# A change to a kernel

A Trainium2 kernel in Tile for eight cores. Each change is traced through the code before it is run; then its result is given, and at the end why.

## The inputs

From the reference program:

~~~python
kernel_name = 'mk_conv_attn_hybrid_d2_conv_nhwc128_r4_942bb1'
~~~

The reference program's inputs, by name, type and shape, before any split over the cores:

~~~text
x: bfloat16 [16, 56, 56, 32]
L0_conv_norm1_g: bfloat16 [32]
L0_conv_norm1_b: bfloat16 [32]
L0_conv_qkv_w: bfloat16 [96, 32]
L0_conv_qkv_b: bfloat16 [96]
L0_conv_out_w: bfloat16 [32, 32]
L0_conv_out_b: bfloat16 [32]
L0_conv_pe_table: bfloat16 [4, 169]
L0_conv_norm2_g: bfloat16 [32]
L0_conv_norm2_b: bfloat16 [32]
L0_conv_mlp_w1: bfloat16 [128, 32]
L0_conv_mlp_b1: bfloat16 [128]
L0_conv_mlp_w2: bfloat16 [32, 128]
L0_conv_mlp_b2: bfloat16 [32]
L1_attn_Wq: bfloat16 [32, 32]
L1_attn_bq: bfloat16 [32]
L1_attn_Wk: bfloat16 [32, 32]
L1_attn_bk: bfloat16 [32]
L1_attn_Wv: bfloat16 [32, 32]
L1_attn_bv: bfloat16 [32]
L1_ffn_gate_w: bfloat16 [16, 32]
L1_ffn_gate_b: bfloat16 [16]
L1_ffn_weight1: bfloat16 [16, 33, 128]
L1_ffn_weight2: bfloat16 [16, 129, 32]
~~~

## The kernel

This version passes the check below. Parts that the changes do not touch are left out, as marked.

~~~python
import numpy as np
import ml_dtypes
import concourse.bass as bass
from concourse import mybir
F = mybir.dt.float32
BF = mybir.dt.bfloat16
A = mybir.ActivationFunctionType
O = mybir.AluOpType
X = mybir.AxisListType.X
PSUM = bass.MemoryType.PSUM
NCORES = 8
D1 = 2
TURNS = '0s 1s0 0s 0s 01 0s1 0s11 01 0s1 s1 0s1 0s1 0s1 0s1 00s1 00s1 0s1 0s1 0s1 0s1 0s1 0s11 0s1 0s1'.split()
EN = mybir.EngineType
JOBS = ("xt", "ln1", "ln2", "gp1", "gp3", "vm0", "vm1", "qt")
ON_ACT = (("11111011", "11111011"), ("00000011", "00000011"))
BESIDE = ("", "")
MAN0 = {EN.PE, EN.Activation, EN.Pool}
GRP = [list(range(NCORES))]
def input_shard_spec():
    return {"x": (("core_a", "core_b", "hbm"), None, None, None)}
def _consts():
    cb = {}
    I32 = np.eye(32)
    C = I32 - 1.0 / 32
# ... lines 26 to 52 left out
    D = np.zeros((128, 32))
# ... lines 54 to 58 left out
    onec[31::32] = 1
    cb["onecol"] = np.repeat(onec, 2, axis=1)
    sb = np.zeros((128, 2, 128))
    sb[8, 0] = 1
    sb[10, 1] = 1
    cb["selb"] = sb.reshape(128, 256)
    bd64 = np.zeros((128, 4, 32))
    for j in range(4):
        bd64[16 * j : 16 * j + 16, j] = 1
    cb["bd64"] = bd64.reshape(128, 128)
    cf = {}
    cf["ident"] = np.eye(128)
    cf["avg4"] = np.kron(np.ones((4, 4)) / 4, I32)
    mh = np.zeros((128, 4))
    for p in range(128):
        mh[p, (p % 32) // 8] = 1
    cf["maskh"] = mh
    mj = np.zeros((128, 4))
    for p in range(128):
        mj[p, p // 32] = 1
    cf["maskj"] = mj
    hb = np.zeros((128, 32))
    hb[:32] = np.kron(np.eye(4), np.ones((8, 8)))
    cf["hblk"] = hb
    lm = np.zeros((128, 128))
    lm[16:64, :] = -1e30
    lm[0:16, 64:128] = -1e30
    cf["lmask"] = lm
    se = np.zeros((128, 64))
    se[:64] = np.kron(np.ones((4, 4)), np.eye(16))
    cf["sele"] = se
    j8 = np.zeros((128, 4, 8))
    for j in range(4):
        j8[16 * j : 16 * j + 16, j] = 1
    cf["jm8"] = j8.reshape(128, 32)
    return cb, cf
def _pack(d):
    off, o, arrs = {}, 0, []
    for k, v in d.items():
        off[k] = (o, v.shape[1])
        o += v.shape[1]
        arrs.append(v)
    return np.concatenate(arrs, axis=1), off
class K:
    pass
def load_consts(tc, ins, pool, k, _):
    nc = tc.nc
    cb, cf = _consts()
    cbv, cbo = _pack(cb)
    cfv, cfo = _pack(cf)
    cbd = nc.inline_tensor(np.ascontiguousarray(cbv).astype(ml_dtypes.bfloat16), name="cpack_b")
    cfd = nc.inline_tensor(np.ascontiguousarray(cfv).astype(np.float32), name="cpack_f")
    cbt = pool.tile([128, cbv.shape[1]], BF, name="cbt")
    cft = pool.tile([128, cfv.shape[1]], F, name="cft")
    k.xr0 = load_x(tc, ins, pool, 0, (nc.sync, nc.scalar))
    nc.scalar.dma_start(out=cbt[:], in_=cbd[:, :])
    nc.sync.dma_start(out=cft[:], in_=cfd[:, :])
    k.b = {n: cbt[:, o : o + w] for n, (o, w) in cbo.items()}
    k.f = {n: cft[:, o : o + w] for n, (o, w) in cfo.items()}
    vr = pool.tile([11, 32], BF, name="vr")
    vr128 = pool.tile([12, 128], BF, name="vr128")
    P = "L0_conv_"
    def row(eng, dst, name, n=32):
        eng.dma_start(out=dst, in_=ins[name][:].rearrange("(a b) -> a b", b=n))
    def load(shape, src, name, eng=nc.scalar):
        t = pool.tile(shape, BF, name=name)
        eng.dma_start(out=t[:], in_=src)
        return t
    qkvw = load([96, 32], ins[P + "qkv_w"][:, :], "qkvw", nc.sync)
    row(nc.scalar, vr[0:1, :], P + "norm1_g")
    row(nc.sync, vr[1:2, :], P + "norm1_b")
    row(nc.scalar, vr[2:5, :], P + "qkv_b")
    row(nc.sync, vr[6:7, :], P + "norm2_g")
    row(nc.gpsimd, vr[5:6, :], P + "out_b")
    row(nc.gpsimd, vr[7:8, :], P + "norm2_b")
    row(nc.gpsimd, vr128[11:12, :], P + "mlp_b1", 128)
    row(nc.gpsimd, vr[8:9, :], P + "mlp_b2")
    row(nc.gpsimd, vr[9:10, :], "L1_attn_bq")
    row(nc.gpsimd, vr[10:11, :], "L1_attn_bv")
    tb = pool.tile([49, 4, 91], BF, name="tb")
    tab = ins[P + "pe_table"]
    for a in range(7):
        src = bass.AP(tab.tensor if hasattr(tab, "tensor") else tab, a, [[13, 7], [169, 4], [1, 85]])
        nc.sync.dma_start(out=tb[a * 7 : a * 7 + 7, :, 0:85], in_=src)
    wo = load([32, 32], ins[P + "out_w"][:, :], "wo", nc.sync)
    w1 = load([128, 32], ins[P + "mlp_w1"][:, :], "w1", nc.sync)
    w2 = load([32, 128], ins[P + "mlp_w2"][:, :], "w2", nc.sync)
    k.tabrow = pool.tile([128, 676], BF, name="tabrow")
    nc.sync.dma_start(out=k.tabrow[:], in_=bass.AP(tab.tensor if hasattr(tab, "tensor") else tab, 0, [[0, 128], [1, 676]]))
    def later():
        k.raw["aq"] = load([32, 32], ins["L1_attn_Wq"][:, :], "aq", nc.sync)
        k.raw["ak"] = load([32, 32], ins["L1_attn_Wk"][:, :], "ak", nc.sync)
        k.raw["av"] = load([32, 32], ins["L1_attn_Wv"][:, :], "av", nc.sync)
        k.raw["gw"] = load([16, 32], ins["L1_ffn_gate_w"][:, :], "gw", nc.sync)
        k.w1e = load([33, 16, 128], ins["L1_ffn_weight1"][:, :, :].rearrange("e d h -> d e h"), "w1e", nc.sync)
        k.w2e = load([128, 16, 32], ins["L1_ffn_weight2"][:, 0:128, :].rearrange("e h o -> h e o"), "w2e", nc.sync)
        b2e = pool.tile([64, 32], BF, name="b2e")
        for j in range(4):
            nc.sync.dma_start(out=b2e[16 * j : 16 * j + 16, :], in_=ins["L1_ffn_weight2"][:, 128, :])
        k.b2e = b2e
    k.later = later
    k.eps5 = pool.tile([128, 1], F, name="eps5")
    nc.vector.memset(k.eps5[:], 1e-5)
    k.mhalf = pool.tile([128, 16], F, name="mhalf")
    nc.vector.memset(k.mhalf[:], -0.5)
    k.expo = pool.tile([128, 8], F, name="expo")
    nc.vector.memset(k.expo[:, 0:4], 0.25)
    nc.vector.memset(k.expo[:, 4:8], 0.5)
    k.lims = pool.tile([128, 3], F, name="lims")
    for i, lim in enumerate((SAFE_QK / 1.02, SAFE, SAFE_T)):
        nc.vector.memset(k.lims[:, i : i + 1], 1.0 / lim)
    k.one32 = pool.tile([32, 128], F, name="one32")
    nc.vector.memset(k.one32[:], 1.0)
    k.pool_small = pool
    k.oneb = pool.tile([128, 128], BF, name="oneb")
    nc.vector.memset(k.oneb[:], 1.0)
    k.raw = dict(vr=vr, vr128=vr128, qkvw=qkvw, wo=wo, w1=w1, w2=w2, tb=tb)
    return k
SAFE = 76.0
SAFE_QK, SAFE_T = 68.0, 12.0
S32 = float(1.0 / np.sqrt(32.0))
def safe_scale(k, V, bound, name, safe):
    sc = k.pool_small.tile([128, 1], F, name=name)
    V.reciprocal(sc[:], bound)
    V.tensor_scalar(sc[:], sc[:], safe, 1.0, op0=O.mult, op1=O.min)
    return sc
def table_tile(k, pool, ps, V, T, lim):
    bt = pool.tile([113, 4, 7, 7], BF, name="bt")
    pf = ps.tile([128, 512], F, name="wpf", tag="b")
    T.matmul(pf[:, 0:196], k.b["sel49"][0:49, :], k.bt1[:].rearrange("p h t r -> p (h t r)"), start=True, stop=True)
    V.tensor_scalar(bt[:].rearrange("p h t r -> p (h t r)"), pf[0:113, 0:196], lim, -lim, op0=O.min, op1=O.max)
    return bt
def query_weights(k, pool, ps, V, T, sc):
    pf = ps.tile([128, 512], F, name="wpf", tag="b")
    T.matmul(pf[:, 0:128], k.aq4, k.ak4, start=True, stop=True)
    T.matmul(pf[:, 128:129], k.ak4, k.vcb[0:32, 9:10], start=True, stop=True)
    mj, u = k.f["maskj"], pool.tile([128, 1], F, name="ucol")
    if sc is None:
        V.tensor_scalar(u[:], pf[:, 128:129], S32, None, op0=O.mult)
    else:
        mjs = pool.tile([128, 4], F, name="maskjs")
        V.tensor_scalar(mjs[:], mj, sc[:], None, op0=O.mult)
        mj = mjs
        V.tensor_scalar(u[:], pf[:, 128:129], sc[:], S32, op0=O.mult, op1=O.mult)
    a4m = pool.tile([128, 4, 128], BF, name="a4m")
    for j in range(4):
        V.tensor_scalar(a4m[:, j, :], pf[:, 0:128], mj[:, j : j + 1], S32, op0=O.mult, op1=O.mult)
    return a4m, u
def setup(tc, ins, k, pool, ps):
    nc = tc.nc
    vr, vr128, qkvw, wo, w1, w2, tb = (k.raw[n] for n in ("vr", "vr128", "qkvw", "wo", "w1", "w2", "tb"))
    V = nc.vector
    T = nc.tensor
    idb = k.b["ident"]
    bdm = k.b["bdmask"].rearrange("p (j c) -> p j c", j=4)
    def rep4(t, rows, n):
        r = pool.tile([rows, 4, n], BF, name=f"rep{rep4.i}")
        rep4.i += 1
        V.tensor_copy(r[:], t.unsqueeze(1).to_broadcast([rows, 4, n]))
        return r
    rep4.i = 0
    V.tensor_copy(vr128[0:11, :].rearrange("p (j c) -> p j c", j=4), vr[:, :].unsqueeze(1).to_broadcast([11, 4, 32]))
    pt = ps.tile([128, 1024], BF, name="wps", tag="b")
    T.transpose(pt[:, 0:12], vr128[:, :], idb[0:12, 0:12])
    vc = pool.tile([128, 12], F, name="vc")
    vcb = pool.tile([128, 12], BF, name="vcb")
    V.tensor_copy(vc[:], pt[:, 0:12])
    V.tensor_copy(vcb[:], pt[:, 0:12])
    k.vc = vc
    qw4 = rep4(qkvw[:], 96, 32)
    yield
    pt = ps.tile([128, 1024], BF, name="wps", tag="b")
    T.transpose(pt[:, 0:96], qw4[:].rearrange("p j c -> p (j c)"), idb[0:96, 0:96])
    wraw = pool.tile([128, 96], BF, name="wraw")
    wg = pool.tile([128, 96], BF, name="wg")
    V.tensor_copy(wraw[:], pt[:, 0:96])
    V.tensor_scalar(wg[:], pt[:, 0:96], vc[:, 0:1], None, op0=O.mult)
    sq8 = float(1.0 / np.sqrt(8.0))
    def blockdiag(src, name, scale=1.0, dt=BF):
        t = pool.tile([128, 4, 32], dt, name=name)
        V.scalar_tensor_tensor(t[:], src.unsqueeze(1).to_broadcast([128, 4, 32]), scale, bdm, op0=O.mult, op1=O.mult)
        return t[:].rearrange("p j c -> p (j c)")
    k.bdq = blockdiag(wg[:, 0:32], "bdq", sq8)
    k.bdk = blockdiag(wg[:, 32:64], "bdk")
    k.bdv = blockdiag(wg[:, 64:96], "bdv")
    def bc4(ap, n):
        r = rep4(ap, 32, n)
        return r[:].rearrange("p j c -> p (j c)")
    yield
    pf = ps.tile([128, 512], F, name="wpf", tag="b")
    T.matmul(pf[:, 0:1], bc4(wraw[0:32, 0:32], 32), vcb[0:32, 1:2], start=True, stop=True)
    k.biasq = pool.tile([128, 1], F, name="biasq")
    V.tensor_scalar(k.biasq[:], pf[:, 0:1], vc[:, 2:3], sq8, op0=O.add, op1=O.mult)
    yield
    hblk = k.f["hblk"][0:32, :]
    pf = ps.tile([128, 512], F, name="wpf", tag="b")
    T.matmul(pf[0:32, 0:32], wg[0:32, 0:32], wg[0:32, 0:32], start=True, stop=True)
    T.matmul(pf[0:32, 32:64], wg[0:32, 32:64], wg[0:32, 32:64], start=True, stop=True)
    gram = pool.tile([32, 2, 32], F, name="gram")
    V.tensor_tensor(gram[:], pf[0:32, 0:64].rearrange("p (g c) -> p g c", g=2), hblk.unsqueeze(1).to_broadcast([32, 2, 32]), op=O.mult)
    pf = ps.tile([128, 512], F, name="wpf", tag="b")
    T.matmul(pf[0:32, 0:1], wraw[0:32, 64:96], vcb[0:32, 1:2], start=True, stop=True)
    bvt = pool.tile([32, 1], BF, name="bvt")
    V.tensor_scalar(bvt[:], pf[0:32, 0:1], vc[0:32, 4:5], None, op0=O.add)
    yield
    pf = ps.tile([128, 512], F, name="wpf", tag="b")
    T.matmul(pf[0:32, 0:32], gram[:, 0, :], gram[:, 1, :], start=True, stop=True)
    T.matmul(pf[0:32, 32:64], gram[:, 1, :], gram[:, 0, :], start=True, stop=True)
    T.matmul(pf[0:32, 64:65], gram[:, 1, :], k.biasq[0:32, :], start=True, stop=True)
    rr = pool.tile([32, 65], F, name="rr")
    V.tensor_copy(rr[:], pf[0:32, 0:65])
    r2 = pool.tile([32, 32], F, name="r2")
    V.tensor_tensor(r2[:], rr[:, 0:32], rr[:, 32:64], op=O.mult)
    sv = pool.tile([32, 2], F, name="sv")
    V.tensor_reduce(sv[:, 0:1], r2[:], axis=X, op=O.add)
    V.tensor_tensor(sv[:, 1:2], rr[:, 64:65], k.biasq[0:32, :], op=O.mult)
    pf = ps.tile([128, 512], F, name="wpf", tag="b")
    T.matmul(pf[:, 0:32], bc4(wo[:, :], 32), k.b["cblk"][0:32, 0:32], start=True, stop=True)
    k.bdo = blockdiag(pf[:, 0:32], "bdo")
    cwo = pool.tile([32, 32], BF, name="cwo")
    V.tensor_copy(cwo[:], pf[0:32, 0:32])
    yield
    pf = ps.tile([128, 512], F, name="wpf", tag="b")
    T.matmul(pf[:, 0:1], bc4(cwo[:, :], 32), bvt[:, :], start=True, stop=False)
    T.matmul(pf[:, 0:1], bc4(k.b["cblk"][0:32, 0:32], 32), vcb[0:32, 5:6], start=False, stop=True)
    k.biaso = pool.tile([128, 1], F, name="biaso")
    V.tensor_copy(k.biaso[:], pf[:, 0:1])
    k.bt1 = pool.tile([49, 4, 7, 7], BF, name="bt1")
    V.tensor_copy(k.bt1[:], tb[:].rearrange("p h (r t) -> p h t r", t=13)[:, :, 0:7, :])
    k.bt = table_tile(k, pool, ps, V, T, SAFE_T)
    pf = ps.tile([128, 512], F, name="wpf", tag="b")
    for i in range(2):
        T.matmul(pf[:, 4 * i : 4 * i + 4], sv[:, i : i + 1].to_broadcast([32, 128]), hblk[:, 0:32:8], start=True, stop=True)
    bw = pool.tile([128, 8], F, name="bw")
    V.tensor_scalar(bw[:], pf[:, 0:8], 1e-30, None, op0=O.max)
    G = nc.gpsimd
    G.tensor_tensor(bw[:], bw[:], k.expo[:], op=O.pow)
    yield
    bs = pool.tile([128, 4], F, name="bs")
    V.tensor_scalar(bs[:], bw[:, 4:8], float(np.sqrt(32)), None, op0=O.mult)
    V.scalar_tensor_tensor(bs[:], bw[:, 0:4], 32 * sq8, bs[:], op0=O.mult, op1=O.add)
    k.bound = pool.tile([128, 4], F, name="bound")
    V.tensor_reduce(k.bound[:, 0:1], bs[:], axis=X, op=O.max)
    scw = safe_scale(k, V, k.bound[:, 0:1], "scw", SAFE_QK / 1.02)
    k.maskq = pool.tile([128, 4], F, name="maskq")
# ... lines 304 to 306 left out
    pt = ps.tile([128, 1024], BF, name="wps", tag="b")
    T.transpose(pt[:, 0:128], w14[:].rearrange("p j c -> p (j c)"), idb)
    w1r = pool.tile([32, 128], BF, name="w1r")
    k.w1g = pool.tile([128, 128], BF, name="w1g")
# ... lines 311 to 313 left out
    pf = ps.tile([128, 512], F, name="wpf", tag="b")
    T.matmul(pf[:, 0:1], w1r[:], vcb[0:32, 7:8], start=True, stop=True)
    k.biasm = pool.tile([128, 1], F, name="biasm")
    V.tensor_scalar(k.biasm[:], pf[:, 0:1], vc[:, 11:12], None, op0=O.add)
    yield
    pt = ps.tile([128, 1024], BF, name="wps", tag="b")
# ... lines 320 to 323 left out
    k.w2t = pool.tile([128, 32], BF, name="w2t")
    V.tensor_copy(k.w2t[:], pt[:, 0:32])
    aqt = pool.tile([32, 32], BF, name="aqt")
    akt = pool.tile([32, 32], BF, name="akt")
# ... lines 328 to 332 left out
    pf = ps.tile([128, 512], F, name="wpf", tag="b")
    T.matmul(pf[0:32, 0:32], aqt[:, :], akt[:, :], start=True, stop=True)
    T.matmul(pf[0:32, 32:33], akt[:, :], vcb[0:32, 9:10], start=True, stop=True)
    sa = pool.tile([32, 33], F, name="sa")
    V.tensor_copy(sa[:], pf[0:32, 0:33])
    V.tensor_tensor(sa[:], sa[:], sa[:], op=O.mult)
    sg = pool.tile([32, 2], F, name="sg")
# ... lines 340 to 342 left out
    pf = ps.tile([128, 512], F, name="wpf", tag="b")
    T.matmul(pf[:, 0:2], k.one32[:], sg[:], start=True, stop=True)
    bg = pool.tile([128, 2], F, name="bg")
# ... lines 346 to 354 left out
    k.flag = pool.tile([1, 1], mybir.dt.int32, name="flag")
# ... lines 356 to 359 left out
    pf = ps.tile([128, 512], F, name="wpf", tag="b")
    T.matmul(pf[:, 0:32], bc4(k.b["dmat"][0:32, :], 32), av[:, :], start=True, stop=True)
    k.w33 = pool.tile([128, 33], BF, name="w33")
# ... lines 363 to 365 left out
    pf = ps.tile([128, 512], F, name="wpf", tag="b")
# ... lines 367 to 369 left out
    k.b2bc = pool.tile([128, 32], F, name="b2bc")
    k.bvbc = pool.tile([128, 32], F, name="bvbc")
# ... lines 372 to 375 left out
    pt = ps.tile([128, 1024], BF, name="wps", tag="b")
    T.transpose(pt[:, 0:16], gw4[:].rearrange("p j c -> p (j c)"), idb[0:16, 0:16])
    k.bdg = pool.tile([128, 4, 16], F, name="bdg")
    V.tensor_tensor(k.bdg[:], pt[:, 0:16].unsqueeze(1).to_broadcast([128, 4, 16]), bdm[:, :, 0:16], op=O.mult)
def load_x(tc, ins, pool, img, engs):
    x = ins["x"]
    xr = pool.tile([112, 28, 32], BF, name=f"xr{img}")
    engs[0].dma_start(out=xr[0:56, 3:28, :], in_=x[img, :, 0:25, :])
    engs[1].dma_start(out=xr[56:112, :, :], in_=x[img, :, 25:53, :])
    engs[0].dma_start(out=xr[0:56, 0:3, :], in_=x[img, :, 53:56, :])
    return xr
def load_xu(tc, ins, pool, img):
    nc = tc.nc
    x = ins["x"]
    xu = pool.tile([128, 25, 32], BF, name=f"xu{img}")
    flat = x[img, :, :, :].rearrange("r w c -> (r w) c")
    nc.gpsimd.memset(xu[:, 24, :], 0.0)
    for c in range(2):
        nc.sync.dma_start(out=xu[:, 12 * c : 12 * c + 12, :], in_=flat[1536 * c : 1536 * c + 1536, :].rearrange("(p n) c -> p n c", n=12))
    nc.sync.dma_start(out=xu[0:64, 24, :], in_=flat[3072:3136, :])
    return xu
def together(*gens):
    gens = list(gens)
    while gens:
        for g in list(gens):
            if next(g, gens) is gens:
                gens.remove(g)
        yield
def spread(gen, n):
    for _ in gen:
        for _ in range(n):
            yield
def delayed(gen, n):
    for _ in range(n):
        yield
    yield from gen
def alternate(*gens):
    gens = list(gens)
    while gens:
        for g in list(gens):
            if next(g, gens) is gens:
                gens.remove(g)
            else:
                yield
class Stage0:
    def __init__(self, tc, k, st, w, ps, img, vm, xr, xu, slow=False):
        self.__dict__.update(tc=tc, k=k, st=st, w=w, ps=ps, img=img, vm=vm, xr=xr, xu=xu, slow=slow)
        self.act = img == 0
    def bank(self, name, tag=None, dt=F, n=512):
        return self.ps.tile([128, n], dt, name=name, tag=tag or self.k.tag)
    def on_act(self, job, c):
        return self.slow is False and ON_ACT[self.img][c][JOBS.index(job)] == "1"
    def copy(self, out, in_, act):
        nc = self.tc.nc
        nc.scalar.copy(out, in_) if act else nc.vector.tensor_copy(out, in_)
    def gn(self):
        nc, k, w = self.tc.nc, self.k, self.w0
        V, S, T, G = nc.vector, nc.scalar, nc.tensor, nc.gpsimd
        idb = k.b["ident"]
        xp = w.tile([112, 7, 4, 32], BF, name="xp", bufs=2)
# ... lines 436 to 438 left out
        stats = w.tile([128, 2, 6], F, name="stats", bufs=2)
        self.xt = w.tile([128, 16, 7, 7], BF, name="xt", bufs=2)
# ... lines 441 to 445 left out
        mv = w.tile([128, 2], F, name="mv", bufs=2)
        V.bn_aggr(mv[:], stats[:])
        me = w.tile([128, 2], F, name="me", bufs=2)
# ... lines 449 to 453 left out
        gm = w.tile([128, 4], F, name="gm", bufs=2)
# ... lines 455 to 457 left out
        gr = w.tile([128, 2], F, name="gr", bufs=2)
        S.activation(gr[:, 0:1], gm[:, 3:4], A.Ln, bias=k.eps5[:])
        S.activation(gr[:, 1:2], gr[:, 0:1], A.Exp, scale=-0.5)
        self.sc = w.tile([128, 128], BF, name="sc", bufs=2)
        V.tensor_scalar(self.sc[:], k.b["cblk"], gr[:, 1:2], None, op0=O.mult)
        nb = w.tile([128, 1], BF, name="nb", bufs=2)
# ... lines 464 to 467 left out
        self.cbias = w.tile([128, 1], F, name="cbias", bufs=2)
        V.tensor_copy(self.cbias[:], cb_ps[:, 0:1])
    def layernorm(self, zc, bias, out, act):
        nc, k, w = self.tc.nc, self.k, self.w0
        V, S, T, G = nc.vector, nc.scalar, nc.tensor, nc.gpsimd
        zs = w.tile([128, 392], BF, name="zs", bufs=4)
        sq = w.tile([128, 392], BF, name="sq", bufs=2)
        ln = w.tile([128, 392], F, name="ln", bufs=2)
        rs = w.tile([128, 392], BF, name="rs", bufs=4)
# ... lines 477 to 488 left out
    def window(self, c):
        nc, k, w, ps = self.tc.nc, self.k, self.w0, self.ps
        V, S, T, G = nc.vector, nc.scalar, nc.tensor, nc.gpsimd
        zc = self.bank("zc")
        T.matmul(zc[:, 0:392], self.sc[:], self.xt[:].rearrange("p w t r -> p (w t r)")[:, 392 * c : 392 * c + 392], start=True, stop=True)
        hn = w.tile([128, 408], BF, name="hn", bufs=4)
# ... lines 495 to 500 left out
        qt = w.tile([128, 392], BF, name="qt", bufs=4)
# ... lines 502 to 505 left out
        kt = w.tile([128, 408], BF, name="kt", bufs=4)
        G.memset(kt[:, 392:408], 0.0)
        V.tensor_copy(kt[:, 0:392], k_ps[:, 0:392])
        qbd = w.tile([128, 4, 392], BF, name="qbd", bufs=4)
# ... lines 510 to 524 left out
        on = w.tile([128, 392], BF, name="on", bufs=4)
        def scores(i2):
            sp = [self.bank(f"sc{j}") for j in range(4)]
            for j in range(4):
                o = 64 * (j % 2)
                bt2 = k.bt[o : o + 49].rearrange("p h t r -> p (h t r)").unsqueeze(1).to_broadcast([49, 2, 196])
                T.matmul(sp[j][:, 0:392], k.b["jrev"][o : o + 49, :], bt2, start=True, stop=False, tile_position=(o, 0), skip_group_check=True)
            for hf in range(2):
                for j in range(4):
                    for ab in range(2):
                        wi = 4 * hf + 2 * i2 + ab
                        T.matmul(
                            sp[j][64 * ab : 64 * ab + 64, hf * 196 : hf * 196 + 196],
                            kt[32 * j : 32 * j + 32, wi * 49 : wi * 49 + 64],
                            qbd[32 * j : 32 * j + 32, :, wi * 49 : wi * 49 + 49],
                            start=False, stop=True, tile_position=(32 * j, 64 * ab), skip_group_check=True,
                        )
            p = w.tile([128, 4, 2, 4, 7, 7], BF, name="pw", bufs=4)
            if self.slow:
                for j in range(4):
                    self.exp_max(sp[j], p[:, j].rearrange("p f h t r -> p (f h t r)"))
# ... lines 546 to 549 left out
        def pv(i2, p):
            oz = self.bank("oz", tag="oz")
            ov = oz[:, 0:196].rearrange("p (r j t) -> p j t r", r=7, j=4)
            zv = oz[:, 196:392].rearrange("p (r j t) -> p j t r", r=7, j=4)
            for j in range(4):
                for h in range(4):
                    for hf in range(2):
                        wp = c * 4 + hf * 2 + i2
                        T.matmul(ov[64 * hf : 64 * hf + 64, j, :, :], vmv[:, wp * 4 + j, h, :], p[:, j, hf, h, :, :],
                                 start=(h == 0), stop=(h == 3), tile_position=(0, 64 * hf), skip_group_check=True)
            for jp in range(2):
                for h in range(4):
                    for hf in range(2):
                        T.matmul(zv[64 * hf : 64 * hf + 64, 2 * jp : 2 * jp + 2, :, :], onesm[:, h, :], p[:, 2 * jp : 2 * jp + 2, hf, h, :, :],
                                 start=(h == 0), stop=(h == 3), tile_position=(0, 64 * hf), skip_group_check=True)
            lz = w.tile([128, 196], F, name="lz", bufs=2)
            rz = w.tile([128, 196], F, name="rz", bufs=2)
            S.activation(lz[:], oz[:, 196:392], A.Ln)
            S.activation(rz[:], lz[:], A.Exp, scale=-1.0)
            V.tensor_tensor(on[:, 196 * i2 : 196 * i2 + 196], oz[:, 0:196], rz[:], op=O.mult)
# ... lines 570 to 578 left out
        h2 = w.tile([128, 392], BF, name="h2", bufs=4)
        yield from self.layernorm(oc, k.biaso[:], h2[:], self.on_act("ln2", c))
        yield
        if not hasattr(self, "gp"):
            self.gp = self.w.tile([128, 3136], BF, name="gp", bufs=2)
        gv = self.gp[:].rearrange("p (i ab r hf c) -> p i ab r hf c", i=4, ab=2, r=7, hf=2)
        for R in range(4):
# ... lines 586 to 589 left out
            src = m_ps[:, 0:392].rearrange("p (i r c) -> p i r c", i=2, r=7)
            if R % 2 and self.on_act(f"gp{R}", c):
                S.activation(dst, src, A.Identity, bias=k.biasm[:])
            else:
# ... lines 594 to 596 left out
    def exp_max(self, sp, p):
        nc, k, w = self.tc.nc, self.k, self.w0
        V, S, T = nc.vector, nc.scalar, nc.tensor
        ss = w.tile([128, 392], F, name="ss", bufs=1)
        V.tensor_copy(ss[:], sp[:, 0:392])
        for c in range(4):
            tq = self.bank("tq")
            T.transpose(tq[0:98, 0:128], ss[:, 98 * c : 98 * c + 98], k.f["ident"])
            mx = w.tile([98, 2], F, name="mxw", bufs=2)
            V.tensor_reduce(mx[:], tq[0:98, 0:128].rearrange("p (a x) -> p a x", a=2)[:, :, 0:49], axis=X, op=O.max, negate=True)
            pe = w.tile([98, 128], BF, name="pew", bufs=2)
# ... lines 608 to 613 left out
    def gelu(self):
        nc, k, w = self.tc.nc, self.k, self.w
        S = nc.scalar
        self.g = w.tile([128, 3200], BF, name="g", bufs=2)
# ... lines 618 to 626 left out
        self.x1b = st.tile([128, 28, 32], BF, name=f"x1b{img}")
        nc.gpsimd.memset(self.x1b[:, 25:28, :], 0.0)
        self.x1v = st.tile([128, 25, 32], BF, name=f"x1v{img}")
        nc.gpsimd.memset(self.x1v[:, :, 31:32], 1.0)
        self.vh = st.tile([128, 32], BF, name=f"vh{img}")
        nc.gpsimd.memset(self.vh[:, 31:32], 1.0)
        self.res = st.tile([128, 25, 32], F, name=f"res{img}")
        self.x1t = [st.tile([128, 3 + c, 128], BF, name=f"x1t{img}_{c}") for c in range(2)]
        self.gt = [st.tile([128, 4 if q < 6 else 1, 128], BF, name=f"gt{img}_{q}") for q in range(7)]
        self.xb = w.tile([128, 25, 32], F, name="xb", bufs=2)
        nc.gpsimd.tensor_tensor(self.xb[:], self.xu[:], k.b2bc[:].unsqueeze(1).to_broadcast([128, 25, 32]), op=O.add)
    def tokens(self, c):
        nc, k, w = self.tc.nc, self.k, self.w
        V, S, T, G = nc.vector, nc.scalar, nc.tensor, nc.gpsimd
# ... lines 641 to 648 left out
        t = w.tile([128, 13, 32], F, name="t", bufs=2)[:, 0:nn, :]
        V.tensor_tensor(t, y_ps[:, 0 : nn * 32].rearrange("p (n c) -> p n c", c=32), self.xb[:, sl, :], op=O.add)
        sm = w.tile([128, 13], F, name="sm", bufs=2)[:, 0:nn]
        sq = w.tile([128, 13, 32], F, name="tsq", bufs=2)[:, 0:nn, :]
# ... lines 653 to 658 left out
        m2 = w.tile([128, 13], F, name="m2", bufs=2)[:, 0:nn]
        V.tensor_tensor(m2, sm, sm, op=O.mult)
        tcn = w.tile([128, 13, 32], F, name="tcn", bufs=2)[:, 0:nn, :]
        V.tensor_tensor(tcn, t, sm.unsqueeze(2).to_broadcast([128, nn, 32]), op=O.subtract)
        yield
        vv = w.tile([128, 13], F, name="vv", bufs=2)[:, 0:nn]
        V.tensor_reduce(vv, sq, axis=X, op=O.add)
        V.scalar_tensor_tensor(vv, vv, 1.0 / 32, m2, op0=O.mult, op1=O.subtract)
        rt = w.tile([128, 13], F, name="rt", bufs=2)[:, 0:nn]
        lt = w.tile([128, 13], F, name="lt", bufs=2)[:, 0:nn]
        if not self.act:
            yield
        S.activation(lt, vv, A.Ln, bias=k.eps5[:])
# ... lines 672 to 689 left out
    def query(self, q):
        nc, k = self.tc.nc, self.k
        n4 = 4 if q < 6 else 1
        gps = self.bank("gps")
        x1t = self.x1t[0 if q < 3 else 1][:, q if q < 3 else q - 3, :]
        for jj in range(n4):
            nc.tensor.matmul(gps[:, 128 * jj : 128 * jj + 128], k.a4m[:, jj, :], x1t, start=True, stop=True)
        src = gps[:, 0 : 128 * n4].rearrange("p (n m) -> p n m", m=128)
        if self.act and q == 0:
            nc.scalar.activation(self.gt[q][:], src, A.Identity, bias=k.u[:])
        else:
            nc.vector.tensor_scalar(self.gt[q][:], src, k.u[:], None, op0=O.add)
    def residual(self, c):
        nc, k, w = self.tc.nc, self.k, self.w
        G = nc.gpsimd
        t, tcn, rb = self.rest[c]
        nn = 12 + c
        sl = slice(12 * c, 12 * c + nn)
        x1 = w.tile([128, 13, 32], F, name="x1", bufs=1)[:, 0:nn, :]
        G.tensor_tensor(x1, tcn, rb, op=O.mult)
        G.tensor_tensor(x1, x1, k.bvbc[:].unsqueeze(1).to_broadcast([128, nn, 32]), op=O.add)
        G.tensor_tensor(self.res[:, sl, :], t, x1, op=O.add)
    def queries(self):
        for c, qs in ((0, (6, 1, 2)), (1, (3, 4, 5))):
            self.residual(c)
            for q in qs:
                self.query(q)
                yield
    def windows(self):
        yield from self.gn()
        yield from together(self.window(0), delayed(self.window(1), D1))
    def after(self):
        self.gelu()
        yield
        if not self.act:
            yield
            yield
            yield
        self.rest = {}
        if self.act:
            yield from together(self.tokens(0), self.tokens(1))
        else:
            yield from alternate(self.tokens(0), self.tokens(1))
        self.query(0)
        yield
    def ktile(self, n):
        jj, q = n % 4, n // 4
        return self.x1t[0 if q < 3 else 1][32 * jj : 32 * jj + 32, q if q < 3 else q - 3, :]
    def gcols(self, B, jj):
        return self.gt[B][32 * jj : 32 * jj + 32, :, :].rearrange("p n q -> p (n q)")
class Attn:
    def __init__(self, tc, k, st, w, ps, s0):
        self.__dict__.update(tc=tc, k=k, st=st, w=w, ps=ps, s0=s0, img=s0.img, slow=s0.slow)
        img = self.img
        nc = tc.nc
        self.t2 = st.tile([128, 28, 32], F, name=f"t2_{img}")
        nc.gpsimd.memset(self.t2[:, 24:28, :], 0.0)
        self.x2b = w.tile([128, 28, 32], BF, name="x2b", bufs=2)
        self.L = w.tile([64, 896], F, name="L", bufs=2)
        self.cand = w.tile([64, 56], F, name="cand", bufs=2)
    def units(self):
        us = []
        for B in range(6):
            us += [(B, [[(n, 0, 512)] for n in range(3 * i, 3 * i + 3)]) for i in range(8)]
            if B % 2 == 0:
                us.insert(len(us) - 2, (B, None))
            if B == 1:
                bks = [[(4 * q + jj, 64 * q, 64) for q in range(6)] for jj in range(4)]
                us += [(6, bks[0:3]), (6, bks[3:4])]
        return us
    def scores(self, B, bks):
        nc, k, w, ps, s0 = self.tc.nc, self.k, self.w, self.ps, self.s0
        S, T = nc.scalar, nc.tensor
        s = k.slots(ps)
        k24 = s0.x1t[1][0:32, 3, 0:64]
        if bks is None:
            ph = w.tile([128, 512], BF, name="ph", bufs=2)
            self.ph[B] = self.ph[B + 1] = ph
            for hb in range(2):
                T.matmul(s[64 * hb : 64 * hb + 64, 0, :], k24, s0.gcols(B + hb, 0), start=True, stop=not self.slow,
                         tile_position=(0, 64 * hb), skip_group_check=True)
                self.shift(B + hb, s[64 * hb : 64 * hb + 64, 0, :], 64, 0, 64 * hb)
            S.activation(ph[:], s[:, 0, :], A.Exp)
            return None
        p = w.tile([128, 3, 512], BF, name="p", bufs=5)
        for b, bk in enumerate(bks):
            for n, c0, cn in bk:
                T.matmul(s[:, b, c0 : c0 + cn], s0.ktile(n), s0.gcols(B, n % 4)[:, 0:cn], start=True, stop=not self.slow,
                         tile_position=(32 * (n % 4), 0), skip_group_check=True)
                self.shift(B, s[:, b, c0 : c0 + cn], 128, 32 * (n % 4), 0)
        nb, cc = len(bks), bks[0][-1][1] + bks[0][-1][2]
        if nb == 1:
            T.matmul(s[0:64, 1, 0:64], k24, s0.gcols(6, 0)[:, 0:64], start=True, stop=not self.slow, tile_position=(0, 0), skip_group_check=True)
            self.shift(6, s[0:64, 1, 0:64], 64, 0, 0)
            self.ph[6] = w.tile([64, 64], BF, name="ph6", bufs=2)
            S.activation(self.ph[6][:], s[0:64, 1, 0:64], A.Exp)
        S.activation(p[:, 0:nb, 0:cc], s[:, 0:nb, 0:cc], A.Exp)
        return p
    def shift(self, B, out, rows, row, col):
        if self.slow:
            n = out.shape[-1]
            self.tc.nc.tensor.matmul(out, self.k.oneb[row : row + 1, 0:rows], self.negm[B][row : row + 1, 0:n], start=False, stop=True,
                                     tile_position=(row, col), skip_group_check=True)
    def maxima(self):
        nc, k, w, s0 = self.tc.nc, self.k, self.w, self.s0
        V, T = nc.vector, nc.tensor
        self.negm = []
        for B in range(7):
            nm = w.tile([128, 512], BF, name=f"negm{B}")
            self.negm.append(nm)
            r = 128 if B < 6 else 64
            for nn in range(4 if B < 6 else 1):
                mxs = w.tile([128, 9], F, name="mxs", bufs=2)
                parts = [(32 * (i % 4), s0.x1t[i // 4][32 * (i % 4) : 32 * (i % 4) + 32, 0:3, :].rearrange("p q m -> p (q m)")) for i in range(8)]
                parts.append((0, s0.x1t[1][0:32, 3, 0:64]))
                for i, (row, keys) in enumerate(parts):
                    nk = 384 if i < 8 else 64
                    pm = self.ps.tile([128, 512], F, name="pm", tag=k.tag)
                    T.matmul(pm[0:r, 0:nk], s0.gt[B][row : row + 32, nn, 0:r], keys, start=True, stop=True, tile_position=(row, 0))
                    V.tensor_reduce(mxs[0:r, i : i + 1], pm[0:r, 0:nk], axis=X, op=O.max)
                m1 = w.tile([128, 1], F, name="m1", bufs=2)
                V.tensor_reduce(m1[0:r, :], mxs[0:r, :], axis=X, op=O.max, negate=True)
                pr = self.ps.tile([128, 512], F, name="pr", tag=k.tag)
                T.matmul(pr[:, 0:r], m1[0:r, :].to_broadcast([r, 128]), k.f["ident"][0:r, 0:r], start=True, stop=True)
                V.tensor_copy(nm[:, 128 * nn : 128 * nn + r], pr[:, 0:r])
    def pv(self, B, bks, p, last):
        T = self.tc.nc.tensor
        s0 = self.s0
        nq = 512 if B < 6 else 64
        if B not in self.acc:
            self.acc[B] = self.ps.tile([128, 512], F, name="acc", tag="acc")
        acc = self.acc[B]
        for b, bk in enumerate(bks):
            for n, c0, cn in bk:
                cg = n % 4
                T.matmul(acc[32 * cg : 32 * cg + 32, 0:nq], s0.x1v[:, n, :], p[:, b, c0 : c0 + cn], start=(n < 4), stop=(n >= 21),
                         tile_position=(0, 32 * cg), skip_group_check=True)
        if last:
            hb = B % 2
            T.matmul(acc[0:32, 0:nq], s0.vh[64 * hb : 64 * hb + 64, :], self.ph[B][64 * hb : 64 * hb + 64, 0:nq], start=False, stop=True,
                     tile_position=(64 * hb, 0), skip_group_check=True)
    def stream(self, prev=None):
        us = self.units()
        self.ph, self.acc, self.posts, self.pend, self.lag, self.done = {}, {}, [], [], 2, 0
        self.turn = getattr(self, "turn", ".")
        pend = self.pend
        if prev:
            self.posts, pend = prev.posts, prev.pend
            self.pend = pend
        for i, (B, bks) in enumerate(us):
            p = self.scores(B, bks)
            if len(pend) == 2:
                self.retire(*pend.pop(0))
            busy = self.turn not in "pq" and self.step_post()
            if p is not None:
                pend.append((self, B, bks, p, i + 1 == len(us) or us[i + 1][0] != B))
            yield busy
    def drain(self):
        self.lag = 0
        while self.pend:
            self.retire(*self.pend.pop(0))
        while self.posts:
            self.step_post()
    def retire(self, at, B, bks, p, last):
        at.pv(B, bks, p, last)
        if last:
            self.posts.append(at.post(B))
            next(self.posts[-1])
    def step_post(self):
        for post in list(self.posts):
            busy = next(post, self)
            if busy is self:
                self.posts.remove(post)
            elif busy:
                return True
        return False
    def post(self, B):
        nc, k, w, ps, s0 = self.tc.nc, self.k, self.w, self.ps, self.s0
        V, S, T, G = nc.vector, nc.scalar, nc.tensor, nc.gpsimd
        nq = 512 if B < 6 else 64
        acc = self.acc[B]
        accs = w.tile([128, 512], BF, name="accs", bufs=3)
        V.tensor_copy(accs[:, 0:nq], acc[:, 0:nq])
        yield
        yield
        pjt = ps.tile([128, 512], F, name="pj", tag=k.tag)
        pj = pjt[:, 0:132].rearrange("p (n c) -> p n c", c=33)
        rc = w.tile([128, 4], F, name="rc", bufs=3)
        tm = w.tile([128, 4, 32], F, name="tm", bufs=3)
        t2, res = self.t2, s0.res
        if B < 6:
            for nn in range(4):
                T.matmul(pj[:, nn, :], accs[:, 128 * nn : 128 * nn + 128], k.w33[:], start=True, stop=True)
            V.reciprocal(rc[:], pj[:, :, 32])
            V.tensor_tensor(tm[:], pj[:, :, 0:32], rc[:].unsqueeze(2).to_broadcast([128, 4, 32]), op=O.mult)
            V.tensor_tensor(t2[:, 4 * B : 4 * B + 4, :], tm[:], res[:, 4 * B : 4 * B + 4, :], op=O.add)
        else:
            T.matmul(pj[0:64, 0, :], accs[:, 0:64], k.w33[:], start=True, stop=True)
            V.reciprocal(rc[0:64, 0:1], pj[0:64, 0, 32:33])
            V.scalar_tensor_tensor(t2[0:64, 24, :], pj[0:64, 0, 0:32], rc[0:64, 0:1], res[0:64, 24, :], op0=O.mult, op1=O.add)
        t = t2[:, 4 * B : 4 * B + 4, :]
        sm = w.tile([128, 4], F, name="asm", bufs=3)
        V.tensor_reduce(sm[:], t, axis=X, op=O.add)
        tcn = w.tile([128, 4, 32], F, name="atcn", bufs=3)
        V.scalar_tensor_tensor(tcn[:], sm[:].unsqueeze(2).to_broadcast([128, 4, 32]), -1.0 / 32, t, op0=O.mult, op1=O.add)
        sq = w.tile([128, 4, 32], F, name="atsq", bufs=3)
        V.tensor_tensor(sq[:], tcn[:], tcn[:], op=O.mult)
        vv = w.tile([128, 4], F, name="avv", bufs=3)
        V.tensor_reduce(vv[:], sq[:], axis=X, op=O.add)
        rt = w.tile([128, 4], F, name="art", bufs=3)
        if self.lag:
            V.tensor_scalar(vv[:], vv[:], 1.0 / 32, 1e-5, op0=O.mult, op1=O.add)
            G.tensor_tensor(rt[:], vv[:], k.mhalf[:, 0:4], op=O.pow)
        else:
            lt = w.tile([128, 4], F, name="alt", bufs=3)
            S.activation(lt[:], vv[:], A.Ln, bias=k.eps5[:], scale=1.0 / 32)
            S.activation(rt[:], lt[:], A.Exp, scale=-0.5)
        yield 1
        for _ in range(self.lag):
            yield
        x2 = w.tile([128, 4, 32], F, name="x2", bufs=3)
        V.tensor_tensor(x2[:], tcn[:], rt[:].unsqueeze(2).to_broadcast([128, 4, 32]), op=O.mult)
        G.tensor_copy(self.x2b[:, 4 * B : 4 * B + 4, :], x2[:])
        yield
        tp = ps.tile([128, 512], F, name="tp2", tag=k.tag)
        T.transpose(tp[:, 0:128], x2[:].rearrange("p n c -> p (n c)"), k.f["ident"])
        x2t = w.tile([128, 128], F, name="x2t", bufs=3)
        V.tensor_copy(x2t[:], tp[:, 0:128])
        yield 1
        lp = ps.tile([128, 512], F, name="lp", tag=k.tag)
        Lb = self.L[:, 128 * B : 128 * B + 128]
        if B < 6 and not self.lag:
            T.matmul(lp[0:64, 0:128], k.bdg[:].rearrange("p j e -> p (j e)"), x2t[:], start=True, stop=True)
            V.max(self.cand[:, 8 * B : 8 * B + 8], lp[0:64, 0:128])
            S.copy(Lb, lp[0:64, 0:128])
            self.done += 1
            yield 1
            return
        nh = 1 if B == 6 else 2
        for hh in range(nh):
            T.matmul(lp[0:64, 64 * hh : 64 * hh + 64], k.bdg[:].rearrange("p j e -> p (j e)"), x2t[:, 64 * hh : 64 * hh + 64], start=True, stop=True)
            dst, src = Lb[:, 64 * hh : 64 * hh + 64], lp[0:64, 64 * hh : 64 * hh + 64]
            if B < 6:
                V.tensor_copy(dst, src)
            else:
                V.tensor_tensor(dst, src, k.f["lmask"][0:64, 0:64], op=O.add)
                V.tensor_copy(Lb[:, 64:128], k.f["lmask"][0:64, 64:128])
            if hh + 1 < nh:
                yield 1
                lp = ps.tile([128, 512], F, name="lp", tag=k.tag)
# ... lines 940 to 942 left out
    def experts(self):
        nc, k, w, ps, img = self.tc.nc, self.k, self.w, self.ps, self.img
        V, S, T, G = nc.vector, nc.scalar, nc.tensor, nc.gpsimd
        L, t2, x2b = self.L, self.t2, self.x2b
        def bank(name):
            return ps.tile([128, 512], F, name=name, tag=k.tag)
        cand = w.tile([64, 8], F, name="cand8", bufs=2)
        V.max(cand[:], self.cand[:])
        nmx = w.tile([64, 2], F, name="nmx", bufs=2)
        V.tensor_scalar(nmx[:, 0:1], cand[:, 0:1], -1.0, None, op0=O.mult)
        cx = w.tile([64, 4, 8], F, name="cx", bufs=2)
# ... lines 954 to 957 left out
        top = w.tile([64, 8], F, name="top", bufs=2)
# ... lines 959 to 961 left out
        E = [w.tile([64, 512 - 128 * c], F, name=f"E{c}") for c in range(2)]
        zs = w.tile([64, 2], F, name="zsum", bufs=2)
        cp = w.tile([64, 1], F, name="cp", bufs=2)
# ... lines 965 to 969 left out
        dz = w.tile([64, 64], BF, name="dz", bufs=2)
        Mw = [w.tile([64, 512 - 128 * c], BF, name=f"Mw{c}") for c in range(2)]
# ... lines 972 to 975 left out
        zc = w.tile([64, 1], F, name="zcs", bufs=2)
# ... lines 977 to 979 left out
        if img:
            tf, spare = k.slots(ps), k.slots(ps)
            T.matmul(tf[:, 0, :], k.f["ident"], t2[:, 0:16, :].rearrange("p n c -> p (n c)"), start=True, stop=True, skip_group_check=True)
        mt = [w.tile([128, 256 - 64 * c], BF, name=f"mt{c}") for c in range(2)]
        mt_ps = [bank("mt_ps")] * 2
# ... lines 985 to 993 left out
        rz = w.tile([64, 1], F, name="rz64", bufs=2)
        rzr = w.tile([32, 16], F, name="rzr", bufs=2)
# ... lines 996 to 998 left out
        pl = w.tile([33, 16], BF, name="pl")
        G.memset(pl[32:33, :], 1.0)
        half = None
        for n0, n1 in ((0, 25),) if img else ((0, 12), (12, 25)):
# ... lines 1003 to 1005 left out
            if n1 < 25:
                half = w.tile([32, 16], F, name="half", bufs=2)
# ... lines 1008 to 1019 left out
        hT = w.tile([128, 16], BF, name="hT")
# ... lines 1021 to 1028 left out
        oT4 = w.tile([32, 4, 16], BF, name="oT4")
        V.tensor_copy(oT4[:], op[0:32, 0:16].unsqueeze(1).to_broadcast([32, 4, 16]))
        yield
        rp = ps.tile([128, 512], F, name="rp", tag="acc") if img else bank("rp")
        T.matmul(rp[0:64, 0:128], k.b["ident"][0:64, 0:64], k.b2e[:].unsqueeze(1).to_broadcast([64, 4, 32]), start=True, stop=False)
        T.matmul(rp[0:64, 0:128], oT4[:].rearrange("p j e -> p (j e)"), k.b["ident"][0:32, 0:32].unsqueeze(1).to_broadcast([32, 4, 32]), start=False, stop=True)
        rs = w.tile([64, 4, 32], BF, name="rsS")
        V.scalar_tensor_tensor(rs[:], rp[0:64, 0:128].rearrange("p (j c) -> p j c", j=4), rz[:], k.b["bd64"][0:64, :].rearrange("p (j c) -> p j c", j=4), op0=O.mult, op1=O.mult)
        yield
        fin = self.st.tile([128, 28, 32], BF, name=f"fin{img}")
        for q0, q1 in ((0, 4), (4, 7)):
            if q0 and img == 0:
                yield
            add = tf is not None and q0 == 0
            dp = tf[:, 0, :] if add else bank("dp")
            for q in range(q0, q1):
                T.matmul(dp[:, 128 * (q - q0) : 128 * (q - q0) + 128], mwq(q), rs[:].rearrange("p j c -> p (j c)"), start=not add, stop=True, skip_group_check=True)
            if add:
                S.copy(fin[:, 0:16, :], dp.rearrange("p (n c) -> p n c", c=32))
# ... lines 1048 to 1050 left out
def body(tc, ins, sink):
    nc = tc.nc
    k = K()
    with tc.sbuf_pool(name="st", bufs=1) as st:
        with tc.sbuf_pool(name="w", bufs=1) as w:
            class PS:
                def __init__(self, pool, bufs):
                    self.pool, self.bufs = pool, bufs
                def tile(self, shape, dt, name, tag):
                    return self.pool.tile(shape, dt, name=name, tag=tag, bufs=self.bufs[tag])
            with tc.manual_schedule(engines=MAN0):
# ... lines 1062 to 1068 left out
                with tc.tile_pool(name="ps0", bufs=1, space=PSUM) as ps_, tc.sbuf_pool(name="w0", bufs=1) as w0:
                    vms = []
                    for i in range(2):
                        vm = w0.tile([128, 32 * 4 * 64], BF, name=f"vm{i}")
# ... lines 1073 to 1079 left out
                    def img0():
                        yield from s0.windows()
                        yield from s0.after()
# ... lines 1083 to 1089 left out
                    while live:
                        for c in TURNS[n] if n < len(TURNS) else "0s1":
                            if c in live and next(live[c], end) is end:
                                del live[c]
                        n += 1
                with tc.manual_schedule(engines={EN.PE, EN.Activation, EN.DVE, EN.Pool} - MAN0), tc.tile_pool(name="ps1", bufs=1, space=PSUM) as ps_, tc.sbuf_pool(name="w1", bufs=1) as w1:
                    k.tag = "m"
                    ps = PS(ps_, {"s": 2, "acc": 1, "m": 1})
                    s0.ps = s1.ps = ps
                    k.slots = lambda ps: ps.tile([128, 3, 512], F, name="s", tag="s")
                    def finish(at):
                        yield from at.experts()
                        sink(tc, at.img, at.fin, w1)
                    at0, at1 = (Attn(tc, k, st, w1, ps, s) for s in (s0, s1))
                    def late0():
                        while at0.done < 7:
                            yield
                        yield from spread(finish(at0), 1)
                    def weave(at, main, side):
# ... lines 1109 to 1112 left out
                        while True:
# ... lines 1114 to 1117 left out
                            n += 1
                            steps = int(at.turn) if at.turn in "012" else at.turn != "q" and not busy
                            for _ in range(steps):
                                live = live and next(side, end) is not end
                        for _ in side:
                            pass
                    def side():
                        yield from s0.queries()
                        yield from s1.after()
                    def side1():
                        yield from s1.queries()
                        yield from late0()
# ... lines 1130 to 1137 left out
class Few:
    def __init__(self, pool):
        self.pool = pool
    def tile(self, shape, dt, name, bufs=1):
        return self.pool.tile(shape, dt, name=name, bufs=min(bufs, 2))
def careful(tc, k, PS, xrs, xus, sink):
    nc = tc.nc
    with tc.sbuf_pool(name="st2", bufs=1) as st:
        with tc.tile_pool(name="ps2", bufs=1, space=PSUM) as ps_:
            ps = PS(ps_, {"b": 2})
            k.bt = table_tile(k, st, ps, nc.vector, nc.tensor, 3e38)
            k.a4m, k.u = query_weights(k, st, ps, nc.vector, nc.tensor, None)
        k.maskq = k.f["maskh"]
        careful_images(tc, k, PS, xrs, xus, sink)
def careful_images(tc, k, PS, xrs, xus, sink):
    nc = tc.nc
    for i in range(2):
        with tc.sbuf_pool(name=f"st2_{i}", bufs=1) as st, tc.sbuf_pool(name=f"w3_{i}", bufs=1) as w:
            with tc.tile_pool(name=f"ps3_{i}", bufs=1, space=PSUM) as ps_, tc.sbuf_pool(name=f"w0_{i}", bufs=1) as w0:
                k.tag = "b"
                vm = w0.tile([128, 32 * 4 * 64], BF, name="vm")
                nc.gpsimd.memset(vm[:].bitcast(mybir.dt.uint32), 0)
                s0 = Stage0(tc, k, st, w, PS(ps_, {"b": 6, "oz": 2}), i, vm, xrs[i], xus[i], slow=True)
                s0.w0 = Few(w0)
                steps = [s0.gn(), s0.window(0), s0.window(1), s0.after(), s0.queries()]
# ... lines 1163 to 1165 left out
            with tc.tile_pool(name=f"ps4_{i}", bufs=1, space=PSUM) as ps_, tc.sbuf_pool(name=f"w1_{i}", bufs=1) as w1:
                k.tag = "m"
                at = Attn(tc, k, st, w1, PS(ps_, {"s": 2, "acc": 1, "m": 1}), s0)
                at.maxima()
                for _ in at.stream():
# ... lines 1171 to 1175 left out
def gather_sink(outs):
    out = outs[0]
    def sink(tc, i, fin, st):
        nc = tc.nc
        every = [st.tile([128, 8, 384 + 32 * c], BF, name=f"every{i}_{c}") for c in range(2)]
# ... lines 1181 to 1191 left out
def kernel(tc, ins, outs):
    body(tc, ins, gather_sink(outs))
~~~

## The check

Each version is built for the chip and then run in the instruction-level simulator with its race detector on. The run must end, and the outputs must be finite and agree with the reference within bounds. A version can fail by a data race, a semaphore race, a deadlock, NaN or inf, wrong values, a read of memory that it has not written, or a refusal by the build. The simulator fills memory that was never written with NaN and refuses most reads of bytes that still belong to an earlier tile. Tile gives a tile its slot at its first write; tiles of one tag take their slots in the order in which the code first writes them, while other ready work may be reordered; a deadlock over slots is found when the kernel is built. The race detector takes semaphore waits and drains, with what follows from them, as order. Queue order serves between TensorE's matmuls and transposes, except in the row-tile case below; on another engine it does not order a compute instruction's write after an earlier compute instruction's read, whatever the distance. It also counts as data races, when nothing orders them, two engines on one PSUM bank and 32-partition quadrant, reads included; two matmuls from different row tiles of one tiling mode into one bank and quadrant; and two Pool instructions in which different Q7 cores both read or both write the same 16 partitions, the cores being counted from each operand's start partition. A wait on an engine's compute instruction covers its earlier compute instructions. Most reads of SBUF or PSUM bytes last written under another tensor's name are refused, padding included.

## Change 1, to the kernel above

~~~diff
--- before.py
+++ after.py
@@ -167,6 +167,8 @@
     k.lims = pool.tile([128, 3], F, name="lims")
     for i, lim in enumerate((SAFE_QK / 1.02, SAFE, SAFE_T)):
         nc.vector.memset(k.lims[:, i : i + 1], 1.0 / lim)
+    k.zw = pool.tile([128, 128], BF, name="zw")
+    nc.vector.memset(k.zw[:], 0.0)
     k.one32 = pool.tile([32, 128], F, name="one32")
     nc.vector.memset(k.one32[:], 1.0)
     k.pool_small = pool
@@ -813,6 +815,7 @@
                 T.matmul(pr[:, 0:r], m1[0:r, :].to_broadcast([r, 128]), k.f["ident"][0:r, 0:r], start=True, stop=True)
                 V.tensor_copy(nm[:, 128 * nn : 128 * nn + r], pr[:, 0:r])
     def pv(self, B, bks, p, last):
+        k = self.k
         T = self.tc.nc.tensor
         s0 = self.s0
         nq = 512 if B < 6 else 64
@@ -824,6 +827,8 @@
                 cg = n % 4
                 T.matmul(acc[32 * cg : 32 * cg + 32, 0:nq], s0.x1v[:, n, :], p[:, b, c0 : c0 + cn], start=(n < 4), stop=(n >= 21),
                          tile_position=(0, 32 * cg), skip_group_check=True)
+        if B < 6 and not last and not self.slow:
+            T.matmul(acc[:, 0:512], k.zw[:], p[:, 0, :], start=False, stop=False, skip_group_check=True)
         if last:
             hb = B % 2
             T.matmul(acc[0:32, 0:nq], s0.vh[64 * hb : 64 * hb + 64, :], self.ph[B][64 * hb : 64 * hb + 64, 0:nq], start=False, stop=True,
~~~

### Trace

1. The diff, hunk by hunk.
   - `load_consts`: a new tile `k.zw`, [128, 128] BF in SBUF, filled by `nc.vector.memset(k.zw[:], 0.0)`.
   - `Attn.pv`: the local name `k = self.k`.
   - `Attn.pv`: one extra TensorE matmul per unit with `B < 6 and not last and not self.slow`. It reads `k.zw` and `p[:, 0, :]` and writes `acc[:, 0:512]`, all 128 partitions of the one "acc" bank, with `start=False, stop=False`.

2. `k.zw` costs 128 x 2 = 256 bytes per partition in a pool that lasts. The growth is small. The memset writes every byte under that name before `pv` reads it, and Tile orders Vector before TensorE. `self.k` is the object that `load_consts` fills, so the name exists. This closes.

3. Are the operands legal? The stationary operand is [128, 128] bf16 and the moving operand is [128, 512] bf16. The output is 512 fp32, 2 KiB, exactly one bank. That fits the rule of one bank per matmul.

4. Is `p[:, 0, :]` always written? For B in 0..5 `units` gives 8 units, each with three entries `(n, 0, 512)`. So `nb` = 3 and `cc` = 512, and `S.activation(p[:, 0:nb, 0:cc], ...)` fills the tile. The `(B, None)` units give no `p` and are not queued. The short B = 6 units are excluded by `B < 6`. The read is covered.

5. Could 0 times `p` be NaN? That needs an infinite `p`. The fast path scales scores to limits such as `SAFE = 76.0`, and exp(76) is finite in bf16. Some scaling lines are left out, but the printed lines show no infinity.

6. Row tiles: the ordinary matmuls use `tile_position=(0, 32 * cg)` with K = 128, and the new one has K = 128 from row 0. No second row tile appears, so queue order serves. The `vh` matmul, with K = 64, belongs to a last unit, where the new matmul is not issued. No new conflict arises.

7. Now the accumulation, unit by unit for one B. Unit 0 has n = 0, 1, 2, so cg = 0, 1, 2. Each has `start=(n < 4)` true, writing partitions 0-31, 32-63 and 64-95. Then the new matmul writes partitions 0-127 with `start=False`. Has quadrant 3 (96-127) been started in this tile? Its first `start` is n = 3, cg = 3, and that is in unit 1. So in unit 0 the new matmul reaches 32 partitions that nobody has written under this `acc`.

8. What happens in those partitions? The Trainium skill's PSUM page says `first_mm` clears bits only over the bank times the quadrants written, and that a matmul without it accumulates where the bit is set. The starts of n = 0..2 leave quadrant 3 untouched. The "acc" tag has `"acc": 1` buffer, so `acc` of the second block takes the slot of the first. The first block's n = 3, 7, ..., 23 set the bits of all 512 columns of quadrant 3. The new matmul therefore adds 0 to the earlier tile's data, a read-modify-write of bytes last written under the earlier `acc`.

9. Does that spoil values? In unit 1, n = 3 has `start=True`, which clears the bits of quadrant 3 and overwrites. From there on, each zero product adds nothing. Middle unit 4 (n = 12..14) and unit 6 (n = 18..20) add 0 to started quadrants. Unit 7 is last and skips the new matmul. The final numbers would be right, so wrong values are ruled out.

10. Is the stale read still refused? The check refuses most reads of bytes last written under another tensor's name, and accumulation with set bits needs the old contents. At B = 0 of image 0 the bank holds data from the preceding pool, whose lines are partly left out. Even if that first case overwrites on clear bits, the next block meets set bits on every schedule, since TensorE runs in written order here. `skip_group_check=True` concerns the group check and does not write those bytes.

11. Remaining places: slots. `p` has `bufs=5` and is read once more in the same `pv`, so its release moves only slightly. `acc` is released after the `V.tensor_copy` to `accs`, as before, and the new matmul is never issued after the last unit. No wait cycle follows.

12. Weighing: the only fault is the accumulation into quadrant 3 before n = 3 starts it. It is harmless to the final sum, so a pass remains possible if the read inside an accumulating matmul is not checked for its owner. As the check is worded, the forecast is a refused read of an earlier tile's bytes in unit 0 of a block.

Verdict before the run: it reads memory that it has not written, or goes out of bounds (chance of passing: 40 in 100).

### Result

The version read memory that it had not written, or went out of bounds.

~~~text
concourse.bass_interp.WorkerFailure: Worker process crashed during simulation: 1 (exit code 1), 2 (exit code 1), 3 (exit code 1), 4 (exit code 1), 5 (exit code 1), 6 (exit code 1), 7 (exit code 1), 8 (exit code 1)
Worker 1 raised RuntimeError: Attempt to read data for psum tensor acc_1553 (id: 122) accessed memory that's potentially conflicting with
- oz_1290 (line 1065, id: 98)
~~~

## Trying a fix

Steps 7 and 10 found it: `acc_1553` (id 122) is the first block's accumulator. Its unit 0 lets the extra matmul add into partitions 96-127 before n = 3 starts them. The owner there is `oz_1290` (id 98, line 1065), from the preceding PSUM pool.

~~~diff
--- before.py
+++ after.py
@@ -828,5 +828,5 @@
                 T.matmul(acc[32 * cg : 32 * cg + 32, 0:nq], s0.x1v[:, n, :], p[:, b, c0 : c0 + cn], start=(n < 4), stop=(n >= 21),
                          tile_position=(0, 32 * cg), skip_group_check=True)
-        if B < 6 and not last and not self.slow:
+        if B < 6 and bks[0][0][0] >= 3 and not last and not self.slow:
             T.matmul(acc[:, 0:512], k.zw[:], p[:, 0, :], start=False, stop=False, skip_group_check=True)
         if last:
~~~

The first extra matmul of a block now follows n = 3, 4, 5, so n = 0..3 have started all four quadrants over 512 columns under this `acc`. Units 1 to 6 keep it, six of the former seven. The patch adds no tile and no new access. What remains is a second fault hidden by the first, such as an infinite `p` or a tiling conflict between full and 32-column tiles; both look unlikely from the printed lines. Chance of passing: 90 in 100.

The patched version passed the check.

The run confirms that the stale access is gone; the patched version was not run on a chip. The patch cures the fault, since no extra matmul comes before n = 3. It gives up the extra matmul of unit 0 in each block B = 0 to 5 and keeps those of units 1 to 6. The pass also shows that neither second fault named in the forecast stops the check. The printed lines show no other place to mend.

## Why change 1 failed

By the Trainium skill's PSUM page, `first_mm` clears bits only in the quadrants written, and a matmul without it accumulates where bits are set. Before the change, each accumulating matmul in `pv` wrote only the quadrant that its own n < 4 had started, and the `vh` matmul wrote only partitions 0-31.

The last `start=True` matmuls into `oz`, `jp` = 1 and `h` = 0, leave bits set on 2 x 7 x 7 = 98 columns.

Only the checker objects here: by the same page's rules, n = 3 with `start=True` overwrites all 512 columns of quadrant 3, so the stale sum would not survive on a chip.

The trace in hindsight. Steps 7 and 8 decided it, and they hold. Step 10 leaned on the second block and left open whether B = 0 "overwrites on clear bits", resting partly on left-out pool lines. The result settles this: the earlier owner is an `oz` tile of the preceding pool, so an `acc` tile already meets old bytes there. It also settles step 12's doubt whether the read inside an accumulating matmul is checked for its owner. Step 11 named no second fault, and the patched version shows none.

To carry over. When a matmul with `start=False` is added over a whole PSUM bank, count which 32-partition quadrants of that tile an earlier `start=True` has covered at each trip; a zero operand still reads the old contents where bits are set.
